# A change to a kernel

A Trainium2 kernel in raw Bass. Each change is traced through the code before it is run; then its result is given, and at the end why.

## The inputs

From the reference program:

~~~python
kernel_name = 'mk_seq_postln_d1_jaxref_r8_c23313'
_drawn_inputs = setup_inputs
def setup_inputs(seed: int=0):
    np.random.seed(seed)
    _w = jnp.asarray
    def _L0_attn_setup():
        import math
        import jax, jax.numpy as jnp
        import numpy as np
        B, C, D = (4, 256, 128)
        DQ = DV = 64
        H = 16
        key = jax.random.key(seed)
        kx, kq, kk, kv, kw = jax.random.split(key, 5)
        x = jax.random.normal(kx, (B, C, D), dtype=jnp.float32)
        Q = jax.random.normal(kq, (DQ, D, H), dtype=jnp.float32) / math.sqrt(D)
        K = jax.random.normal(kk, (DQ, D, H), dtype=jnp.float32) / math.sqrt(D)
        V = jax.random.normal(kv, (DV, D, H), dtype=jnp.float32) / math.sqrt(D)
        W = jax.random.normal(kw, (D, DV, H), dtype=jnp.float32) / math.sqrt(DV)
        return {'x': x, 'Q': Q, 'K': K, 'V': V, 'W': W}
    _L0_attn_in = _L0_attn_setup()
    def _L0_ffn_setup():
        import jax, jax.numpy as jnp
        import numpy as np
        B, T, C, H, E, K = (4, 128, 128, 512, 8, 2)
        key = jax.random.key(seed)
        ks = jax.random.split(key, 5)
        scale = 0.02
        return {'x': jax.random.normal(ks[0], (B, T, C), dtype=jnp.float32), 'Wg': jax.random.normal(ks[1], (C, E), dtype=jnp.float32) * scale, 'W1': jax.random.normal(ks[2], (E, C, H), dtype=jnp.float32) * scale, 'W3': jax.random.normal(ks[3], (E, C, H), dtype=jnp.float32) * scale, 'W2': jax.random.normal(ks[4], (E, H, C), dtype=jnp.float32) * scale}
    _L0_ffn_in = _L0_ffn_setup()
    _d = {'L0_attn_x': _L0_attn_in['x'], 'L0_attn_Q': _L0_attn_in['Q'], 'L0_attn_K': _L0_attn_in['K'], 'L0_attn_V': _L0_attn_in['V'], 'L0_attn_W': _L0_attn_in['W'], 'L0_ffn_Wg': _L0_ffn_in['Wg'], 'L0_ffn_W1': _L0_ffn_in['W1'], 'L0_ffn_W3': _L0_ffn_in['W3'], 'L0_ffn_W2': _L0_ffn_in['W2']}
    _x0 = _d['L0_attn_x']
    _d['L0_attn_x'] = jax.random.normal(jax.random.fold_in(jax.random.key(seed), 1), (32, 256, 128), dtype=_x0.dtype)
    del _x0
    return _d
def setup_inputs(seed=0):
    import zlib
    import numpy as np
    out = dict(_drawn_inputs(seed))
    spreads = {}
    factors = {'L0_attn_Q': 8.0,
     'L0_attn_K': 8.0,
     'L0_ffn_Wg': 7.786,
     'L0_ffn_W1': 6.866,
     'L0_ffn_W3': 6.826,
     'L0_ffn_W2': 6.834}
    for name, (base, spread) in spreads.items():
        noise = np.random.default_rng([zlib.crc32(name.encode()), seed]).standard_normal(out[name].shape)
        drawn = base * np.exp(spread * noise) if base else spread * noise
        out[name] = jnp.asarray(drawn.astype(out[name].dtype))
    for name, factor in factors.items():
        out[name] = (out[name] * factor).astype(out[name].dtype)
    return out
~~~

## The kernel

This version passes the check below. Parts that the changes do not touch are left out, as marked.

~~~python
from contextlib import ExitStack
import concourse.bass as bass
from concourse import mybir
F32 = mybir.dt.float32
F32R = mybir.dt.float32r
BF16 = mybir.dt.bfloat16
I32 = mybir.dt.int32
U32 = mybir.dt.uint32
ALU = mybir.AluOpType
ACT = mybir.ActivationFunctionType
AX = mybir.AxisListType
P = 128
BIG = 1.0e30
EPS = 1e-05
def wait_alone(eng, met, *waits):
    waits = [(s, c if isinstance(c, int) else eng.to_reg(c)) for s, c in waits]
    eng.wait_ge(met, 1)
    for s, c in waits:
        if not isinstance(c, int) or c > 0:
            eng.wait_ge(s, c)
def attention_phase(nc, ctx, keep, xT, x, wq, wk, wv, wz, wg, w1, w3, w2, x1_dram, slot_list):
    NB, C, D = x.shape
    N = NB * C
    E = wg.shape[1]
    F = w1.shape[2]
    GROUPS = 2 * (C // P) * 2
    H, HD = 16, 64
    NP = H // 2
    UC = 8
    TC = C // P
    TRIPS = NB // 2
    SCALE = 1.0 / P
    RAW = 8
    REGION = N
    def sb(name, shape, dt=F32):
        return ctx.enter_context(nc.sbuf_tensor(name, shape, dt))
    def sem(name):
        return ctx.enter_context(nc.semaphore(name))
    w_raw = sb("w_raw", [P, 4, H * HD])
    wq_hi, wq_lo = sb("wq_hi", [P, H * HD], F32R), sb("wq_lo", [P, H * HD], F32R)
    wk_hi, wk_lo = sb("wk_hi", [P, H * HD], F32R), sb("wk_lo", [P, H * HD], F32R)
# ... lines 42 to 44 left out
    xT_lo = [sb(f"xT_lo{i}", [P, C], F32R) for i in range(2)]
    x_res = [sb(f"x_res{i}", [P, TC, D]) for i in range(2)]
    qk_sb = [sb(f"qk_sb{i}", [P, 2 * C]) for i in range(2)]
    nmax = [sb(f"nmax{i}", [P, 2, 2]) for i in range(2)]
    p_sb = [sb(f"p_sb{i}", [P, 2, 384]) for i in range(2)]
    pT_sb = [sb(f"pT_sb{i}", [P, 2, 384]) for i in range(2)]
    u_sb = [sb(f"u_sb{i}", [P, TC, H * D]) for i in range(2)]
    wv_raw, wz_raw = (u_sb[1][0:HD, t].rearrange("v (h d) -> v h d", d=D) for t in range(2))
    rsum = [sb(f"rsum{i}", [P, 2, 2]) for i in range(2)]
    rinv = [sb(f"rinv{i}", [P, 2, 2]) for i in range(2)]
    r_sb = [sb(f"r_sb{i}", [P, TC, D]) for i in range(2)]
    stats = [sb(f"stats{i}", [P, TC, 6]) for i in range(2)]
    mv = [sb(f"mv{i}", [P, TC, 2]) for i in range(2)]
    veps = [sb(f"veps{i}", [P, TC]) for i in range(2)]
    rstd = [sb(f"rstd{i}", [P, TC]) for i in range(2)]
    x1_cur = [sb(f"x1_cur{i}", [P, TC, D]) for i in range(2)]
    x1T_sb = sb("x1T_sb", [P, C])
    wg_sb = sb("wg_sb", [P, E])
    lg = sb("lg", [P, GROUPS // 2, E])
    top = sb("top", [P, 2, GROUPS // 2])
    eq = sb("eq", [P, GROUPS // 2, E])
# ... lines 66 to 80 left out
    region_i = sb("region_i", [P, E], I32)
    tri = sb("tri", [P, P], BF16)
    ones_b = sb("ones_b", [P, P], BF16)
    x1_cen = [sb(f"x1_cen{i}", [P, TC, D]) for i in range(2)]
    neghalf = sb("neghalf", [P, TC])
    eps = sb("eps", [P, TC])
    ident = sb("ident", [P, P])
    mask = sb("mask", [P, 2 * P])
    S = [ctx.enter_context(nc.psum_tensor(f"psS{i}", [P, 2, 512], F32)) for i in range(2)]
    QK = ctx.enter_context(nc.psum_tensor("psQK", [P, 512], F32))
    Z = [ctx.enter_context(nc.psum_tensor(f"psZ{i}", [P, 512], F32)) for i in range(2)]
    M = ctx.enter_context(nc.psum_tensor("psM", [P, 512], F32))
    WVZ = [S[n // 2][:, n % 2] for n in range(4)]
# ... lines 94 to 114 left out
    u_done = sem("u_done")
    u_evac = sem("u_evac")
    r_ready = sem("r_ready")
    bn_done = sem("bn_done")
    stats_done = sem("stats_done")
# ... lines 120 to 122 left out
    x1_ready = sem("x1_ready")
    x1T_done = sem("x1T_done")
    x1T_evac = sem("x1T_evac")
    logits_done = sem("logits_done")
    lg_ready = sem("lg_ready")
    wg_landed = sem("wg_landed")
    route_step = sem("route_step")
# ... lines 130 to 132 left out
    prefix_done = sem("prefix_done")
    place_ready = sem("place_ready")
    entry_ready = sem("entry_ready")
    scattered = sem("scattered")
    entry_next = sem("entry_next")
# ... lines 138 to 146 left out
    def wait(eng, s, count):
        if not isinstance(count, int) or count > 0:
            eng.wait_ge(s, count)
    w_hi, w_lo, count = keep["w_hi"], keep["w_lo"], keep["count"]
    pieces = [(m, e) for m in range(2) for e in range(E)]
    def raw_piece(n):
        n %= RAW
        return w_raw[:, n // 2, (n % 2) * F:(n % 2 + 1) * F]
    class At:
        def __init__(self, i, k, first, last):
            self.i, self.k, self.first, self.last = i, k, first, last
            self.kb, self.hp = k // NP, k % NP
        def pair(self, off):
            return self.i * (2 * NP) + (self.k + off)
        def has(self, off):
            return (not self.first or self.k + off >= 0) and (not self.last or self.k + off < 2 * NP)
        def batch(self, off):
            return self.i * 2 + (self.kb + off)
        def has_batch(self, off):
            return (not self.first or self.kb + off >= 0) and (not self.last or self.kb + off < 2)
        def has_route(self, hp):
            return self.k % (2 * NP) == {7: 7, 2: NP + 2, 3: NP + 3}[hp] and not (self.first and self.k < 2 * NP)
        def trip(self):
            return self.i + (self.k // (2 * NP) - 1)
        def hp_of(self, off):
            return (self.k + off) % NP
        def par(self, off):
            return (self.k + off) % 2
        def bpar(self, off):
            return (self.kb + off) % 2
    def trips(eng, step, tail):
        for k in range(2 * NP):
            step(At(0, k, True, False))
        with eng.Fori(1, TRIPS - 1) as i:
            for k in range(2 * NP):
                step(At(i, k, False, False))
        for k in range(2 * NP + tail):
            step(At(TRIPS - 1, k, False, True))
    DRAIN = NP + 4
    @block.sync
    def _(sp):
        def load_xT(b, j):
            sp.dma_start(xT_raw[j][:], xT[bass.ds(b, 1)].rearrange("b p c -> p (b c)")).then_inc(xt_landed[j], 16)
        load_xT(0, 0)
        for n, w in enumerate((wq, wk)):
            sp.dma_start(w_raw[:, n], w).then_inc(w_landed, 16)
        for dst, w in ((wv_raw, wv), (wz_raw, wz)):
            sp.dma_start(dst, w).then_inc(wvz_landed, 16)
        def load_x(b, j):
            sp.dma_start(x_res[j][:], x[bass.ds(b, 1)].rearrange("b (t p) d -> p (b t) d", p=P)).then_inc(xr_landed[j], 16)
        def step(at):
            if at.hp != 0:
                return
            if at.has_batch(2):
                wait(sp, xt_split, at.batch(1))
                load_xT(at.batch(2), at.bpar(2))
            if at.has_batch(-1):
                wait(sp, x1_ready, at.batch(0))
                sp.dma_start(x1_dram[bass.ds(at.batch(-1), 1)].rearrange("b (t p) d -> p (b t) d", p=P),
                             x1_cur[at.bpar(-1)][:]).then_inc(x1_stored[at.bpar(-1)], 16)
            if at.has_batch(1):
                wait(sp, r_ready, at.batch(0))
                load_x(at.batch(1), at.bpar(1))
        load_x(0, 0)
        load_xT(1, 1)
        sp.dma_start(wg_sb[:], wg).then_inc(wg_landed, 16)
        trips(sp, step, 1 + NP)
        for j in range(2):
            sp.wait_ge(x1_stored[j], 16 * TRIPS)
    @block.gpsimd
    def _(pool):
        nc.gpsimd.memset(ident[:], 0.0).then_inc(consts, 1)
        nc.gpsimd.memset(mask[:], 0.0).then_inc(consts, 1)
        nc.gpsimd.memset(tri[:], 1.0).then_inc(consts, 1)
        nc.gpsimd.memset(ones_b[:], 1.0).then_inc(consts, 1)
        nc.gpsimd.memset(neghalf[:], -0.5).then_inc(consts, 1)
        nc.gpsimd.memset(eps[:], EPS).then_inc(consts, 1)
        pool.wait_ge(consts, 6)
        nc.gpsimd.affine_select(out=ident[:], in_=ident[:], compare_op=ALU.not_equal, fill=1.0, base=0,
                                pattern=[[-1, P]], channel_multiplier=1).then_inc(consts, 1)
        nc.gpsimd.affine_select(out=mask[:, P:], in_=mask[:, P:], compare_op=ALU.is_ge, fill=BIG, base=0,
                                pattern=[[-1, P]], channel_multiplier=1).then_inc(consts, 1)
        nc.gpsimd.affine_select(out=tri[:], in_=tri[:], compare_op=ALU.is_gt, fill=0.0, base=0,
                                pattern=[[1, P]], channel_multiplier=-1).then_inc(consts, 1)
        rows = slot_list.shape[0] // P
# ... lines 232 to 241 left out
        def load_piece(n):
            m, e = pieces[n]
            pool.dma_start(raw_piece(n), (w1, w3)[m][e]).then_inc(f_landed[n % RAW], 16)
        def split_piece(n):
            m, e = pieces[n]
            pool.wait_ge(f_hi_done, n + 1)
            nc.gpsimd.tensor_tensor(w_lo[m][:, e], raw_piece(n), w_hi[m][:, e].bitcast(F32), ALU.subtract).then_inc(f_ready, 1)
            if n + RAW < len(pieces):
                pool.wait_ge(f_ready, n + 1)
                load_piece(n + RAW)
        def scatter(t):
            wait_alone(pool, consts, (entry_ready, t + 1))
            for g in range(GROUPS):
                if g:
                    wait_alone(pool, consts, (scattered, (t * GROUPS + g) * 16))
                nc.gpsimd.indirect_dma_start(out=slot_list, out_offset=bass.IndirectOffsetOnAxis(ap=slot_u[:, g:g + 1], axis=0),
                                             in_=entry[:, g], in_offset=None).then_inc(scattered, 16)
            pool.wait_ge(scattered, (t + 1) * (GROUPS * 16))
            nc.gpsimd.tensor_tensor(entry[:, :, 0:2], entry[:, :, 0:2], entry_step[:], ALU.add).then_inc(entry_next, 1)
        def split(b, j, n_trip):
            pool.wait_ge(xt_landed[j], n_trip)
            wait(pool, qk_done, (b - 1) * NP)
            wait(pool, u_done, (b - 1) * UC)
            pool.wait_ge(xt_hi_done, b + 1)
            nc.gpsimd.tensor_tensor(xT_lo[j][:], xT_raw[j][:], xT_hi[j][:].bitcast(F32), ALU.subtract).then_inc(xt_split, 1)
        def step(at):
            if at.first and 2 * at.k < len(pieces):
                for n in (2 * at.k, 2 * at.k + 1):
                    split_piece(n)
            if at.has_route(3):
                scatter(at.trip())
            if at.hp == NP - 1 and at.has_batch(2):
                split(at.batch(2), at.bpar(2), (at.i + (at.kb + 2) // 2) * 16 + 16)
            if at.hp != 0:
                return
            if at.has_batch(-1):
                j = at.bpar(-1)
                b = at.batch(-1)
                wait(pool, stats_done, b + 1)
                if not (at.first and at.kb < 3):
                    wait(pool, x1_stored[j], at.i * 16 + ((at.kb - 1) // 2) * 16)
                nc.gpsimd.tensor_tensor(veps[j][:], mv[j][:, :, 1], eps[:], ALU.add).then_inc(veps_done, 1)
                pool.wait_ge(veps_done, b + 1)
                nc.gpsimd.tensor_tensor(rstd[j][:], veps[j][:], neghalf[:], ALU.pow).then_inc(rstd_done, 1)
                pool.wait_ge(rstd_done, b + 1)
                nc.gpsimd.tensor_tensor(x1_cen[j][:], r_sb[j][:], mv[j][:, :, 0:1].to_broadcast([P, TC, D]),
                                        ALU.subtract).then_inc(cen_done, 1)
                pool.wait_ge(cen_done, b + 1)
                nc.gpsimd.tensor_tensor(x1_cur[j][:], x1_cen[j][:], rstd[j][:].unsqueeze(2).to_broadcast([P, TC, D]),
                                        ALU.mult).then_inc(x1_ready, 1)
        split(0, 0, 16)
# ... lines 293 to 300 left out
        pool.wait_ge(w2_landed, 16 * E)
        trips(pool, step, DRAIN)
    @block.scalar
    def _(act):
        act.wait_ge(w_landed, 32)
        for n, (hi, s) in enumerate(((wq_hi, -SCALE), (wk_hi, 1.0))):
            nc.scalar.activation(hi[:], w_raw[:, n], ACT.Copy, scale=s).then_inc(w_hi_done, 1)
        def qk_copy(at, off):
            n = at.pair(off)
            act.wait_ge(qk_done, n + 1)
            wait(act, scores_done, n - 1)
            nc.scalar.activation(qk_sb[at.par(off)][:], QK[:], ACT.Copy).then_inc(qk_evac, 1)
        def xt_high(b, j, n_trip):
            act.wait_ge(xt_landed[j], n_trip)
            wait(act, qk_done, (b - 1) * NP)
            wait(act, u_done, (b - 1) * UC)
            nc.scalar.activation(xT_hi[j][:], xT_raw[j][:], ACT.Copy).then_inc(xt_hi_done, 1)
        def u_copy(b, j, c):
            act.wait_ge(u_done, b * UC + (c + 1))
            if c == 0:
                wait(act, z_step, (b - 1) * NP)
            t, quarter = c % 2, c // 2
            nc.scalar.activation(u_sb[j][:, t, quarter * 512:quarter * 512 + 512], M[:], ACT.Copy).then_inc(u_evac, 1)
        def step(at):
            if at.has(0):
                n = at.pair(0)
                j = at.par(0)
                wait(act, pT_done, n - 1)
                wait(act, rinv_done, n - 1)
                for h in range(2):
                    act.wait_ge(max_done, n * 4 + (h * 2 + 2))
                    for c, (o, w) in enumerate(((0, 256), (256, 128))):
                        nc.scalar.activation(p_sb[j][:, h, o:o + w], S[j][:, h, o:o + w], ACT.Exp, bias=nmax[j][:, h, c:c + 1],
                                             scale=-1.0, accum_out=rsum[j][:, h, c:c + 1]).then_inc(p_ready, 1)
            if at.has(1):
                qk_copy(at, 1)
            if at.first and 2 * at.k < len(pieces):
                for n in (2 * at.k, 2 * at.k + 1):
                    m, e = pieces[n]
                    act.wait_ge(f_landed[n % RAW], n // RAW * 16 + 16)
                    nc.scalar.activation(w_hi[m][:, e], raw_piece(n), ACT.Copy).then_inc(f_hi_done, 1)
            if at.hp == 4 and at.has_batch(-1):
                act.wait_ge(x1T_done, at.batch(0))
                wait(act, logits_done, at.batch(-1))
                nc.scalar.activation(x1T_sb[:], M[:, 0:C], ACT.Copy).then_inc(x1T_evac, 1)
            if at.has_route(7):
                act.wait_ge(gap_ready, at.trip() + 1)
                wait(act, entry_ready, at.trip())
                nc.scalar.activation(egap[:], gap[:], ACT.Exp).then_inc(egap_ready, 1)
            if at.hp == NP - 1 and at.has_batch(2):
                xt_high(at.batch(2), at.bpar(2), (at.i + (at.kb + 2) // 2) * 16 + 16)
            if at.has_batch(1):
                u_copy(at.batch(1), at.bpar(1), at.hp)
        xt_high(0, 0, 16)
        qk_copy(At(0, 0, True, False), 0)
        xt_high(1, 1, 16)
        act.wait_ge(wvz_done, 1)
        for q in range(4):
            cols = slice(q * 512, q * 512 + 512)
            nc.scalar.activation(wvz_hi[:, cols], WVZ[q], ACT.Copy, scale=1.0 / H).then_inc(wvz_hi_done, 1)
        for c in range(UC):
            u_copy(0, 0, c)
        trips(act, step, DRAIN)
    @block.vector
    def _(dve):
# ... lines 366 to 369 left out
        def step(at):
            if at.has(0):
                n = at.pair(0)
                j = at.par(0)
                wait_alone(dve, consts, (scores_done, n + 1), (p_ready, (n - 1) * 4))
                for h in range(2):
                    for c, (o, w) in enumerate(((0, 256), (256, 128))):
                        s_ap = S[j][:, h, o:o + w]
                        nc.vector.tensor_tensor_reduce(out=s_ap, in0=s_ap, in1=mask[:, 2 * P - w:], scale=1.0, scalar=3.0e38,
                                                       op0=ALU.add, op1=ALU.min, accum_out=nmax[j][:, h, c:c + 1]).then_inc(max_done, 1)
            if at.has(-1):
                n = at.pair(-1)
                j = at.par(-1)
                dve.wait_ge(pT_done, n + 1)
                wait(dve, z_step, n - 1)
                nc.vector.tensor_copy(pT_sb[j][:], S[j][:, :, 0:384]).then_inc(pT_evac, 1)
            if at.has(0):
                n = at.pair(0)
                j = at.par(0)
                dve.wait_ge(p_ready, n * 4 + 4)
                nc.vector.reciprocal(rinv[j][:], rsum[j][:]).then_inc(rinv_done, 1)
                dve.wait_ge(rinv_done, n + 1)
                for h in range(2):
                    for c, (o, w) in enumerate(((0, 256), (256, 128))):
                        p = p_sb[j][:, h, o:o + w]
                        last = nc.vector.tensor_scalar(p, p, rinv[j][:, h, c:c + 1], None, ALU.mult)
                last.then_inc(p_scaled, 1)
            if at.hp == 2 and at.has_batch(-1):
                b, j = at.batch(-1), at.bpar(-1)
                dve.wait_ge(z_step, at.batch(0) * NP)
                dve.wait_ge(xr_landed[j], (at.i + (at.kb - 1) // 2) * 16 + 16)
                wait(dve, x1_ready, b - 1)
                nc.vector.tensor_tensor(r_sb[j][:], Z[j][:, 0:TC * D].rearrange("p (t d) -> p t d", t=TC), x_res[j][:],
                                        ALU.add).then_inc(r_ready, 1)
                dve.wait_ge(r_ready, b + 1)
                for t in range(TC):
                    last = nc.vector.bn_stats(stats[j][:, t], r_sb[j][:, t])
                last.then_inc(bn_done, 1)
                wait_alone(dve, consts, (bn_done, b + 1))
                for t in range(TC):
                    last = nc.vector.bn_aggr(mv[j][:, t], stats[j][:, t])
                last.then_inc(stats_done, 1)
            if at.hp == 5 and at.has_batch(-1):
                jt = at.bpar(-1) * TC
                dve.wait_ge(logits_done, at.batch(0))
                nc.vector.tensor_copy(lg[:, jt:jt + TC], M[:, 0:TC * E].rearrange("p (t e) -> p t e", e=E)).then_inc(lg_ready, 1)
            if at.has_route(7):
                choose(at.trip())
            if at.has_route(2):
                assign(at.trip())
        T4 = GROUPS // 2
        STEPS = 16
        def choose(t):
            n = [0]
            def link(ins):
                n[0] += 1
                ins.then_inc(route_step, 1)
                dve.wait_ge(route_step, t * STEPS + n[0])
            def first_of(values, c):
                link(nc.vector.tensor_reduce(top[:, c], values[:], AX.X, ALU.max))
                link(nc.vector.tensor_tensor(eq[:], values[:], top[:, c].unsqueeze(2).to_broadcast([P, T4, E]), ALU.is_equal))
                link(nc.vector.tensor_tensor(lg2[:] if c else eq[:], eq[:], desc[:], ALU.mult))
                link(nc.vector.tensor_reduce(rank[:], (lg2 if c else eq)[:], AX.X, ALU.max))
                link(nc.vector.tensor_tensor(onehot[:, :, c], (lg2 if c else eq)[:],
                                             rank[:].unsqueeze(2).to_broadcast([P, T4, E]), ALU.is_equal))
            dve.wait_ge(lg_ready, t * 2 + 2)
            wait(dve, place_ready, t)
            first_of(lg, 0)
            link(nc.vector.scalar_tensor_tensor(out=lg2[:], in0=onehot[:, :, 0], scalar=-BIG, in1=lg[:], op0=ALU.mult, op1=ALU.add))
            first_of(lg2, 1)
            nc.vector.tensor_copy(onehot_b[:], onehot[:]).then_inc(onehot_ready, 1)
            wait(dve, egap_ready, t)
            nc.vector.tensor_tensor(gap[:], top[:, 1], top[:, 0], ALU.subtract).then_inc(gap_ready, 1)
            assert n[0] == 11
        def assign(t):
            n = [11]
            def link(ins):
                n[0] += 1
                ins.then_inc(route_step, 1)
                dve.wait_ge(route_step, t * STEPS + n[0])
            counts = M[:, 0:(GROUPS + 1) * E].rearrange("p (g e) -> p g e", e=E)
            dve.wait_ge(prefix_done, t + 1)
            wait(dve, entry_next, t)
            link(nc.vector.tensor_tensor(place[:], counts[:, 0:GROUPS], count[:].unsqueeze(1).to_broadcast([P, GROUPS, E]), ALU.add))
            link(nc.vector.tensor_tensor(place[:], place[:], onehot[:].rearrange("p t c e -> p (t c) e"), ALU.mult))
            nc.vector.tensor_tensor(count[:], count[:], counts[:, GROUPS], ALU.add).then_inc(place_ready, 1)
            link(nc.vector.tensor_reduce(slot_f[:], place[:], AX.X, ALU.add))
            nc.vector.tensor_copy(slot_u[:], slot_f[:])
            dve.wait_ge(egap_ready, t + 1)
            link(nc.vector.tensor_scalar(egap1[:], egap[:], 1.0, None, ALU.add))
            w = entry[:].rearrange("p (t c) w -> p t c w", c=2)[:, :, :, 2].bitcast(F32)
            link(nc.vector.reciprocal(w[:, :, 0], egap1[:]))
            nc.vector.tensor_tensor(w[:, :, 1], w[:, :, 0], egap[:], ALU.mult).then_inc(entry_ready, 1)
            assert n[0] == STEPS
# ... lines 464 to 471 left out
        dve.wait_ge(route_init, 7)
        trips(dve, step, DRAIN)
    @block.tensor
    def _(pe):
        def project(at, off):
            n = at.pair(off)
            cols = slice(at.hp_of(off) * P, at.hp_of(off) * P + P)
            b_off = (at.k + off) // NP - at.kb
            if at.hp_of(off) == 0:
                pe.wait_ge(xt_split, at.batch(b_off) + 1)
            wait(pe, qk_evac, n)
            j = at.bpar(b_off)
            for o, hi, lo in ((0, wq_hi, wq_lo), (C, wk_hi, wk_lo)):
                out = QK[:, o:o + C]
                nc.tensor.matmul(out, hi[:, cols], xT_hi[j][:], start=True, stop=False)
                nc.tensor.matmul(out, lo[:, cols], xT_hi[j][:], start=False, stop=False)
                last = nc.tensor.matmul(out, hi[:, cols], xT_lo[j][:], start=False, stop=True)
            last.then_inc(qk_done, 1)
        def scores(at):
            n = at.pair(0)
            j = at.par(0)
            wait(pe, pT_evac, n - 1)
            pe.wait_ge(qk_evac, n + 1)
            for o, q0, nk in ((0, P, 2 * P), (2 * P, 0, P)):
                for h in range(2):
                    r = slice(h * HD, h * HD + HD)
                    last = nc.tensor.matmul(S[j][:, h, o:o + nk], qk_sb[j][r, q0:q0 + P], qk_sb[j][r, C:C + nk], start=True, stop=True)
            last.then_inc(scores_done, 1)
        def transpose_p(at, off):
            n = at.pair(off)
            j = at.par(off)
            pe.wait_ge(p_scaled, n + 1)
            for h in range(2):
                for c in range(3):
                    last = nc.tensor.transpose(S[j][:, h, c * P:c * P + P], p_sb[j][:, h, c * P:c * P + P], ident[:])
            last.then_inc(pT_done, 1)
        def values(at, off):
            n = at.pair(off)
            j = at.par(off)
            hp = at.hp_of(off)
            b_off = (at.k + off) // NP - at.kb
            b = at.batch(b_off)
            jb = at.bpar(b_off)
            wait_u = hp % 2 == 0
            if wait_u:
                pe.wait_ge(u_evac, b * UC + (hp + 2))
            if hp == 0:
                wait(pe, r_ready, b - 1)
            pe.wait_ge(pT_evac, n + 1)
            for h in range(2):
                cols = slice((2 * hp + h) * D, (2 * hp + h + 1) * D)
                for t, block, tu in ((0, 2, 0), (1, 0, 0), (1, 1, 1)):
                    last = nc.tensor.matmul(Z[jb][:, t * D:t * D + D], pT_sb[j][:, h, block * P:block * P + P],
                                            u_sb[jb][:, tu, cols], start=(hp == 0 and h == 0 and t == 0),
                                            stop=(hp == NP - 1 and h == 1), skip_group_check=True)
            last.then_inc(z_step, 1)
        def u_chunk(b, j, c):
            wait(pe, u_evac, b * UC + c)
            pe.wait_ge(xt_split, b + 1)
            t, quarter = c % 2, c // 2
            cols = slice(quarter * 512, quarter * 512 + 512)
            rows = slice(t * P, t * P + P)
            nc.tensor.matmul(M[:], xT_hi[j][:, rows], wvz_hi[:, cols], start=True, stop=False)
            nc.tensor.matmul(M[:], xT_lo[j][:, rows], wvz_hi[:, cols], start=False, stop=False)
            nc.tensor.matmul(M[:], xT_hi[j][:, rows], wvz_lo[:, cols], start=False, stop=True).then_inc(u_done, 1)
        def step(at):
            if at.has(0):
                scores(at)
            if at.has(1):
                project(at, 1)
            b, hp = at.batch(0), at.hp
            def m_free():
                if at.has_batch(1):
                    pe.wait_ge(u_evac, at.batch(1) * UC + hp)
                elif at.has_batch(0):
                    pe.wait_ge(u_evac, at.batch(1) * UC)
            if hp == 4 and at.has_batch(-1):
                pe.wait_ge(x1_ready, b)
                m_free()
                j = at.bpar(-1)
                for t in range(TC):
                    last = nc.tensor.transpose(M[:, t * P:t * P + P], x1_cur[j][:, t], ident[:])
                last.then_inc(x1T_done, 1)
            if hp == 5 and at.has_batch(-1):
                pe.wait_ge(x1T_evac, b)
                m_free()
                for t in range(TC):
                    last = nc.tensor.matmul(M[:, t * E:t * E + E], x1T_sb[:, t * P:t * P + P], wg_sb[:], start=True, stop=True)
                last.then_inc(logits_done, 1)
            if at.has_route(2):
                pe.wait_ge(onehot_ready, at.trip() + 1)
                m_free()
                oh = onehot_b[:].rearrange("p t c e -> p (t c) e")
                nc.tensor.matmul(M[:, 0:GROUPS * E], tri[:], oh.rearrange("p g e -> p (g e)"), start=True, stop=False,
                                 skip_group_check=True)
                for g in range(GROUPS):
                    last = nc.tensor.matmul(M[:, (g + 1) * E:(GROUPS + 1) * E].rearrange("p (g e) -> p g e", e=E), ones_b[:],
                                            oh[:, g:g + 1].to_broadcast([P, GROUPS - g, E]), start=False,
                                            stop=(g == GROUPS - 1), skip_group_check=True)
                last.then_inc(prefix_done, 1)
            if at.has(-1):
                transpose_p(at, -1)
            if at.has(-2):
                values(at, -2)
            if at.has_batch(1):
                if hp == 4 and at.has_batch(-1):
                    pe.wait_ge(x1T_evac, b)
                if hp == 5 and at.has_batch(-1):
                    pe.wait_ge(lg_ready, b)
                if at.has_route(2):
                    pe.wait_ge(place_ready, at.trip() + 1)
                u_chunk(at.batch(1), at.bpar(1), hp)
        pe.wait_ge(consts, 9)
        pe.wait_ge(wvz_landed, 32)
        for h in range(H):
            last = nc.tensor.matmul(WVZ[h // 4][:, h % 4 * D:h % 4 * D + D], wv_raw[:, h], wz_raw[:, h], start=True, stop=True)
        last.then_inc(wvz_done, 1)
        pe.wait_ge(w_ready, 2)
        pe.wait_ge(wg_landed, 16)
        project(At(0, 0, True, False), 0)
        pe.wait_ge(w_ready, 6)
        for c in range(UC):
            u_chunk(0, 0, c)
        trips(pe, step, DRAIN)
def experts_phase(nc, ctx, keep, x1, slot_list, y):
    w1_hi, w3_hi = keep["w_hi"]
# ... lines 598 to 600 left out
    E, F = w1_hi.shape[1:]
    N = x1.shape[0] * x1.shape[1]
    D = x1.shape[2]
    A = F // P
    REGION = N
    RING = 8
    LAG = 6
    TILES = 2 * N // P + E
    TRIPS = TILES // RING
    assert TRIPS * RING == TILES
    def sb(name, shape, dt=F32):
        return ctx.enter_context(nc.sbuf_tensor(name, shape, dt))
    def ps(name):
        return ctx.enter_context(nc.psum_tensor(name, [P, 512], F32))
    def sem(name):
        return ctx.enter_context(nc.semaphore(name))
    ident = sb("ident2", [P, P])
    base_i = sb("base_i", [P, E], I32)
    slot_i = sb("slot_i", [P, TILES, E], I32)
# ... lines 620 to 643 left out
    XT, HT, YO = ps("psXT"), ps("psHT"), ps("psYO")
# ... lines 645 to 662 left out
    def wait(eng, s, value):
        if not isinstance(value, int) or value > 0:
            eng.wait_ge(s, value)
    class At:
        def __init__(self, i, k, first, last):
            self.i, self.k, self.first, self.last = i, k, first, last
        def tile(self, off):
            return self.i * RING + (self.k + off)
        def has(self, off):
            return (not self.first or self.k + off >= 0) and (not self.last or self.k + off < RING)
        def ring(self, off, n=RING):
            return (self.k + off) % n
        def use(self, off):
            return self.i + (self.k + off) // RING
    def trips(eng, step, tail=RING):
        for k in range(RING):
            step(At(0, k, True, False))
        for k in range(RING):
            step(At(1, k, False, False))
        with eng.Fori(2, TRIPS - 1) as i:
            for k in range(RING):
                step(At(i, k, False, False))
        for k in range(RING + tail):
            step(At(TRIPS - 1, k, False, True))
    @block.sync
    def _(sp):
        def load_slots(at, off):
            r = at.ring(off)
            wait(sp, y_stored, (at.tile(off) - RING + 1) * 16)
            row = sp.value_load(table[0:1, 0, bass.ds(at.tile(off), 1)], min_val=0, max_val=E * REGION)
            sp.dma_start(entry[r][:], slot_list[bass.ds(row, P)]).then_inc(slots_landed[r], 16)
        sp.wait_ge(table_ready, 1)
        trips(sp, lambda at: at.has(0) and load_slots(at, 0), 0)
    @block.gpsimd
    def _(pool):
        nc.gpsimd.memset(ident[:], 0.0).then_inc(consts, 1)
        pool.wait_ge(consts, 1)
        nc.gpsimd.affine_select(out=ident[:], in_=ident[:], compare_op=ALU.not_equal, fill=1.0, base=0,
                                pattern=[[-1, P]], channel_multiplier=1).then_inc(consts, 1)
        nc.gpsimd.iota(base_i[:], pattern=[[REGION, E]], base=0, channel_multiplier=0).then_inc(iotas, 1)
        nc.gpsimd.iota(slot_i[:], pattern=[[1, TILES], [0, E]], base=0, channel_multiplier=0).then_inc(iotas, 1)
        def step(at):
            if at.has(0):
                r = at.ring(0)
                wait_alone(pool, consts, (slots_landed[r], at.use(0) * 16 + 16), (xT_done, at.tile(0) - RING + 1))
                nc.gpsimd.indirect_dma_start(out=xg[r][:], out_offset=None, in_=x1.rearrange("b c d -> (b c) d"),
                                             in_offset=bass.IndirectOffsetOnAxis(ap=entry[r][:, 0:1], axis=0)
                                             ).then_inc(x_gathered[r], 16)
            if at.has(-LAG):
                r = at.ring(-LAG)
                wait_alone(pool, consts, (y_ready, at.tile(1 - LAG)), (y_stored, at.tile(-LAG) * 16))
                nc.gpsimd.indirect_dma_start(out=y, out_offset=bass.IndirectOffsetOnAxis(ap=entry[r][:, 1:2], axis=0),
                                             in_=y_sb[r][:], in_offset=None).then_inc(y_stored, 16)
        trips(pool, step)
        pool.wait_ge(y_stored, TILES * 16)
    @block.scalar
    def _(act):
        def x_high(at, off):
            act.wait_ge(xT_done, at.tile(off + 1))
            wait(act, up_done, at.tile(off) - RING + 1)
            nc.scalar.activation(xg_hi[at.ring(off)][:], XT[:, 0:P], ACT.Copy).then_inc(xT_hi_done, 1)
        def step(at):
            if at.has(0):
                j = at.ring(0, 2)
                act.wait_ge(up_done, at.tile(1))
                wait(act, hid_ready, at.tile(-1))
                nc.scalar.activation(gate[j][:], H1[j][:], ACT.Silu).then_inc(gate_done, 1)
            if at.has(2):
                x_high(at, 2)
            if at.has(-2):
                act.wait_ge(down_done, at.tile(-1))
                wait(act, y_stored, (at.tile(-2) - RING + 1) * 16)
                r = at.ring(-2)
                nc.scalar.activation(y_sb[r][:], YO[:, 0:D], ACT.Copy, scale=entry[r][:, 2:3].bitcast(F32)).then_inc(y_ready, 1)
            if at.has(-1):
                j = at.ring(-1, 2)
                act.wait_ge(hidT_done, at.tile(0))
                wait(act, down_done, at.tile(-2))
                nc.scalar.activation(hidT_sb[j][:], HT[:], ACT.Copy).then_inc(hidT_evac, 1)
        for n in range(2):
            x_high(At(0, n, True, False), 0)
        trips(act, step)
    @block.vector
    def _(dve):
        n = [0]
        def link(ins):
            n[0] += 1
            ins.then_inc(table_step, 1)
            dve.wait_ge(table_step, n[0])
        dve.wait_ge(iotas, 2)
        link(nc.vector.tensor_copy(base_f[:], base_i[:]))
        link(nc.vector.tensor_tensor(used[:], count[:], base_f[:], ALU.subtract))
        link(nc.vector.tensor_scalar(used_i[:], used[:], float(P - 1), None, ALU.add))
        link(nc.vector.tensor_scalar(tiles_i[:], used_i[:], 7, None, ALU.logical_shift_right))
        link(nc.vector.tensor_copy(tiles[:], tiles_i[:]))
        link(nc.vector.tensor_copy(upto[0][:], tiles[:]))
        for k, d in enumerate((1, 2, 4)):
            a, b = upto[k % 2], upto[(k + 1) % 2]
            nc.vector.tensor_copy(b[:, 0:d], a[:, 0:d])
            link(nc.vector.tensor_tensor(b[:, d:E], a[:, d:E], a[:, 0:E - d], ALU.add))
        total = upto[1]
        link(nc.vector.tensor_scalar(jump[:], tiles[:], -float(P), float(REGION), ALU.mult, ALU.add))
        link(nc.vector.tensor_copy(slot_n[:], slot_i[:]))
        link(nc.vector.tensor_tensor(past[:], slot_n[:], total[:].unsqueeze(1).to_broadcast([P, TILES, E]), ALU.is_ge))
        nc.vector.tensor_reduce(expert_f[:], past[:], AX.X, ALU.add)
        link(nc.vector.tensor_tensor(past_j[:], past[:], jump[:].unsqueeze(1).to_broadcast([P, TILES, E]), ALU.mult))
        link(nc.vector.tensor_reduce(row_f[:], past_j[:], AX.X, ALU.add))
        link(nc.vector.scalar_tensor_tensor(out=row_g[:], in0=slot_n[:, :, 0], scalar=float(P), in1=row_f[:], op0=ALU.mult, op1=ALU.add))
        nc.vector.tensor_scalar(table[:, 0], row_g[:], float(E * REGION), None, ALU.min)
        nc.vector.tensor_scalar(table[:, 1], expert_f[:], float(E - 1), None, ALU.min).then_inc(table_ready, 1)
        def x_low(at, off):
            r = at.ring(off)
            dve.wait_ge(xT_hi_done, at.tile(off + 1))
            nc.vector.tensor_tensor(xg_lo[r][:], XT[:, 0:P], xg_hi[r][:].bitcast(F32), ALU.subtract).then_inc(xT_split, 1)
        def step(at):
            if at.has(0):
                j = at.ring(0, 2)
                dve.wait_ge(gate_done, at.tile(1))
                wait(dve, hidT_done, at.tile(-1))
                nc.vector.tensor_tensor(hid[j][:], H3[j][:], gate[j][:], ALU.mult).then_inc(hid_ready, 1)
            if at.has(2):
                x_low(at, 2)
        for k in range(2):
            x_low(At(0, k, True, False), 0)
        trips(dve, step)
    @block.tensor
    def _(pe):
        def transpose_x(at, off):
            r = at.ring(off)
            pe.wait_ge(x_gathered[r], at.use(off) * 16 + 16)
            wait(pe, xT_split, at.tile(off))
            nc.tensor.transpose(XT[:, 0:P], xg[r][:], ident[:]).then_inc(xT_done, 1)
        def expert(at, off):
            return pe.value_load(table[0:1, 1, bass.ds(at.tile(off), 1)], min_val=0, max_val=E - 1)
        def up(at):
            j, r = at.ring(0, 2), at.ring(0)
            e = bass.ds(expert(at, 0), 1)
            pe.wait_ge(xT_split, at.tile(1))
            wait(pe, hid_ready, at.tile(-1))
            for out, hi, lo in ((H1[j], w1_hi, w1_lo), (H3[j], w3_hi, w3_lo)):
                w_h, w_l = (w[:, e].rearrange("p e f -> p (e f)") for w in (hi, lo))
                nc.tensor.matmul(out[:], xg_hi[r][:], w_h, start=True, stop=False)
                nc.tensor.matmul(out[:], xg_lo[r][:], w_h, start=False, stop=False)
                last = nc.tensor.matmul(out[:], xg_hi[r][:], w_l, start=False, stop=True)
            last.then_inc(up_done, 1)
        def transpose_hid(at, off):
            j = at.ring(off, 2)
            pe.wait_ge(hid_ready, at.tile(off + 1))
            wait(pe, hidT_evac, at.tile(off))
            for a in range(A):
                last = nc.tensor.transpose(HT[:, a * P:a * P + P], hid[j][:, a * P:a * P + P], ident[:])
            last.then_inc(hidT_done, 1)
        def down(at, off):
            j = at.ring(off, 2)
            e = bass.ds(expert(at, off), 1)
            pe.wait_ge(hidT_evac, at.tile(off + 1))
            wait(pe, y_ready, at.tile(off))
            w = w2[:, e].rearrange("p e f -> p (e f)")
            for a in range(A):
                last = nc.tensor.matmul(YO[:, 0:D], hidT_sb[j][:, a * P:a * P + P], w[:, a * D:a * D + D],
                                        start=(a == 0), stop=(a == A - 1))
            last.then_inc(down_done, 1)
        def step(at):
            if at.has(0):
                up(at)
            if at.has(2):
                transpose_x(at, 2)
            if at.has(-2):
                down(at, -2)
            if at.has(-1):
                transpose_hid(at, -1)
        pe.wait_ge(consts, 2)
        pe.wait_ge(table_ready, 1)
        for k in range(2):
            transpose_x(At(0, k, True, False), 0)
        trips(pe, step)
def finish_phase(nc, ctx, x1, y, out):
    NB, C, D = x1.shape
    N = NB * C
    TB = 4
    STEPS = N // (P * TB)
    def sb(name, shape, dt=F32):
        return ctx.enter_context(nc.sbuf_tensor(name, shape, dt))
    def sem(name):
        return ctx.enter_context(nc.semaphore(name))
    R = 4
# ... lines 849 to 873 left out
    def rows(a, n):
        return a[n * P * TB:(n + 1) * P * TB].rearrange("(t p) d -> p t d", p=P)
    xf, of = (a.rearrange("b c d -> (b c) d") for a in (x1, out))
    @block.sync
    def _(sp):
        for n in range(STEPS):
            r = n % R
            if n >= R:
                sp.wait_ge(sum2, n - R + 1)
            sp.dma_start(xa[r][:], rows(xf, n)).then_inc(landed[r], 16)
            sp.dma_start(ya[r][:], rows(y, n)).then_inc(landed[r], 16)
            sp.dma_start(yb[r][:], rows(y[N:2 * N], n)).then_inc(landed[r], 16)
    @block.vector
    def _(dve):
        def shift(n):
            j = n % 2
            dve.wait_ge(rs_done, n + 1)
            nc.vector.scalar_tensor_tensor(out=nm[j][:], in0=mv[j][:, :, 0], scalar=-1.0, in1=rs[j][:], op0=ALU.mult,
                                           op1=ALU.mult).then_inc(nm_done, 1)
        for n in range(STEPS):
            r, j = n % R, n % 2
            dve.wait_ge(landed[r], n // R * 48 + 48)
            nc.vector.tensor_tensor(s1[j][:], xa[r][:], ya[r][:], ALU.add).then_inc(sum1, 1)
            if n:
                shift(n - 1)
            dve.wait_ge(sum1, n + 1)
            if n >= 2:
                dve.wait_ge(o_ready, n - 1)
            nc.vector.tensor_tensor(s2[j][:], s1[j][:], yb[r][:], ALU.add).then_inc(sum2, 1)
            dve.wait_ge(sum2, n + 1)
            for t in range(TB):
                last = nc.vector.bn_stats(st[j][:, t], s2[j][:, t])
            last.then_inc(st_done, 1)
            dve.wait_ge(st_done, n + 1)
            for t in range(TB):
                last = nc.vector.bn_aggr(mv[j][:, t], st[j][:, t])
            last.then_inc(mv_done, 1)
        shift(STEPS - 1)
    @block.gpsimd
    def _(pool):
        nc.gpsimd.memset(neghalf[:], -0.5).then_inc(consts, 1)
        nc.gpsimd.memset(eps[:], EPS).then_inc(consts, 1)
        pool.wait_ge(consts, 2)
        for n in range(STEPS):
            j = n % 2
            pool.wait_ge(mv_done, n + 1)
            nc.gpsimd.tensor_tensor(ve[j][:], mv[j][:, :, 1], eps[:], ALU.add).then_inc(ve_done, 1)
            pool.wait_ge(ve_done, n + 1)
            nc.gpsimd.tensor_tensor(rs[j][:], ve[j][:], neghalf[:], ALU.pow).then_inc(rs_done, 1)
    @block.scalar
    def _(act):
        for n in range(STEPS):
            r, j = n % R, n % 2
            act.wait_ge(nm_done, n + 1)
            if n >= R:
                act.wait_ge(stored[r], n // R * 16)
            for t in range(TB):
                last = nc.scalar.activation(o[r][:, t], s2[j][:, t], ACT.Identity, bias=nm[j][:, t:t + 1], scale=rs[j][:, t:t + 1])
            last.then_inc(o_ready, 1)
            act.wait_ge(o_ready, n + 1)
            act.dma_start(rows(of, n), o[r][:]).then_inc(stored[r], 16)
        for r in range(R):
            act.wait_ge(stored[r], (STEPS - 1 - r) // R * 16 + 16)
def program(nc, xT, x, wq, wk, wv, wz, wg, w1, w3, w2, out):
    NB, C, D = x.shape
    N = NB * C
    E, _, F = w1.shape
    x1 = nc.dram_tensor("x1", [NB, C, D], F32).ap()
    slot_list = nc.dram_tensor("slot_list", [E * N + P, 3], U32).ap()
    y = nc.dram_tensor("y", [2 * N + E * N + P, D], F32).ap()
    with ExitStack() as ctx:
        def sb(name, shape, dt=F32):
            return ctx.enter_context(nc.sbuf_tensor(name, shape, dt))
# ... lines 947 to 958 left out
def kernel(**inputs):
# ... lines 960 to 978 left out
    for name, a in lay.items():
        a = _np.ascontiguousarray(a)
        arrays[f"in_{name}"] = a
        args.append(nc.dram_tensor(f"in_{name}", a.shape, _mybir.dt.from_np(a.dtype), kind="ExternalInput").ap())
    out = nc.dram_tensor("out_0", x.shape, _mybir.dt.float32, kind="ExternalOutput").ap()
# ... lines 984 to 987 left out
~~~

## The check

Each version is built for the chip and then run in the instruction-level simulator with its race detector on. The run must end, and the outputs must be finite and agree with the reference within bounds. A version can fail by a data race, a semaphore race, a deadlock, NaN or inf, wrong values, a read of memory that it has not written, or a refusal by the build. The simulator fills memory that was never written with NaN and refuses most reads of bytes that still belong to an earlier tile. The race detector takes semaphore waits and drains, with what follows from them, as order. Queue order serves between TensorE's matmuls and transposes, except in the row-tile case below; on another engine it does not order a compute instruction's write after an earlier compute instruction's read, whatever the distance. It also counts as data races, when nothing orders them, two engines on one PSUM bank and 32-partition quadrant, reads included; two matmuls from different row tiles of one tiling mode into one bank and quadrant; and two Pool instructions in which different Q7 cores both read or both write the same 16 partitions, the cores being counted from each operand's start partition. A wait on an engine's compute instruction covers its earlier compute instructions. Most reads of SBUF or PSUM bytes last written under another tensor's name are refused, padding included.

## Change 1, to the kernel above

~~~diff
--- before.py
+++ after.py
@@ -26,6 +26,8 @@
     GROUPS = 2 * (C // P) * 2
     H, HD = 16, 64
     NP = H // 2
+    CHOOSE, ASSIGN, SCATTER = 7, NP + 3, NP + 4
+    U_LAG = 2
     UC = 8
     TC = C // P
     TRIPS = NB // 2
@@ -164,8 +166,13 @@
             return self.i * 2 + (self.kb + off)
         def has_batch(self, off):
             return (not self.first or self.kb + off >= 0) and (not self.last or self.kb + off < 2)
+        def u_piece(self):
+            off = 1 if self.hp >= U_LAG else 0
+            if self.has_batch(off) and not (self.first and self.kb + off == 0):
+                return off, (self.hp - U_LAG) % UC
+            return None
         def has_route(self, hp):
-            return self.k % (2 * NP) == {7: 7, 2: NP + 2, 3: NP + 3}[hp] and not (self.first and self.k < 2 * NP)
+            return self.k % (2 * NP) == hp and not (self.first and self.k < 2 * NP)
         def trip(self):
             return self.i + (self.k // (2 * NP) - 1)
         def hp_of(self, off):
@@ -182,7 +189,7 @@
                 step(At(i, k, False, False))
         for k in range(2 * NP + tail):
             step(At(TRIPS - 1, k, False, True))
-    DRAIN = NP + 4
+    DRAIN = NP + 5
     @block.sync
     def _(sp):
         def load_xT(b, j):
@@ -268,7 +275,7 @@
             if at.first and 2 * at.k < len(pieces):
                 for n in (2 * at.k, 2 * at.k + 1):
                     split_piece(n)
-            if at.has_route(3):
+            if at.has_route(SCATTER):
                 scatter(at.trip())
             if at.hp == NP - 1 and at.has_batch(2):
                 split(at.batch(2), at.bpar(2), (at.i + (at.kb + 2) // 2) * 16 + 16)
@@ -342,15 +349,16 @@
             if at.hp == 4 and at.has_batch(-1):
                 act.wait_ge(x1T_done, at.batch(0))
                 wait(act, logits_done, at.batch(-1))
-                nc.scalar.activation(x1T_sb[:], M[:, 0:C], ACT.Copy).then_inc(x1T_evac, 1)
-            if at.has_route(7):
+                nc.scalar.activation(x1T_sb[:], Z[at.bpar(-1)][:, 0:C], ACT.Copy).then_inc(x1T_evac, 1)
+            if at.has_route(CHOOSE):
                 act.wait_ge(gap_ready, at.trip() + 1)
                 wait(act, entry_ready, at.trip())
                 nc.scalar.activation(egap[:], gap[:], ACT.Exp).then_inc(egap_ready, 1)
             if at.hp == NP - 1 and at.has_batch(2):
                 xt_high(at.batch(2), at.bpar(2), (at.i + (at.kb + 2) // 2) * 16 + 16)
-            if at.has_batch(1):
-                u_copy(at.batch(1), at.bpar(1), at.hp)
+            if at.u_piece():
+                off, c = at.u_piece()
+                u_copy(at.batch(off), at.bpar(off), c)
         xt_high(0, 0, 16)
         qk_copy(At(0, 0, True, False), 0)
         xt_high(1, 1, 16)
@@ -412,11 +420,11 @@
             if at.hp == 5 and at.has_batch(-1):
                 jt = at.bpar(-1) * TC
                 dve.wait_ge(logits_done, at.batch(0))
-                nc.vector.tensor_copy(lg[:, jt:jt + TC], M[:, 0:TC * E].rearrange("p (t e) -> p t e", e=E)).then_inc(lg_ready, 1)
-            if at.has_route(7):
+                nc.vector.tensor_copy(lg[:, jt:jt + TC], Z[at.bpar(-1)][:, 0:TC * E].rearrange("p (t e) -> p t e", e=E)).then_inc(lg_ready, 1)
+            if at.has_route(CHOOSE):
                 choose(at.trip())
-            if at.has_route(2):
-                assign(at.trip())
+            if at.has_route(ASSIGN):
+                assign(at.trip(), Z[at.bpar(-1)])
         T4 = GROUPS // 2
         STEPS = 16
         def choose(t):
@@ -441,13 +449,13 @@
             wait(dve, egap_ready, t)
             nc.vector.tensor_tensor(gap[:], top[:, 1], top[:, 0], ALU.subtract).then_inc(gap_ready, 1)
             assert n[0] == 11
-        def assign(t):
+        def assign(t, prefix):
             n = [11]
             def link(ins):
                 n[0] += 1
                 ins.then_inc(route_step, 1)
                 dve.wait_ge(route_step, t * STEPS + n[0])
-            counts = M[:, 0:(GROUPS + 1) * E].rearrange("p (g e) -> p g e", e=E)
+            counts = prefix[:, 0:(GROUPS + 1) * E].rearrange("p (g e) -> p g e", e=E)
             dve.wait_ge(prefix_done, t + 1)
             wait(dve, entry_next, t)
             link(nc.vector.tensor_tensor(place[:], counts[:, 0:GROUPS], count[:].unsqueeze(1).to_broadcast([P, GROUPS, E]), ALU.add))
@@ -540,32 +548,27 @@
             if at.has(1):
                 project(at, 1)
             b, hp = at.batch(0), at.hp
-            def m_free():
-                if at.has_batch(1):
-                    pe.wait_ge(u_evac, at.batch(1) * UC + hp)
-                elif at.has_batch(0):
-                    pe.wait_ge(u_evac, at.batch(1) * UC)
+            aux = Z[at.bpar(-1)]
             if hp == 4 and at.has_batch(-1):
                 pe.wait_ge(x1_ready, b)
-                m_free()
                 j = at.bpar(-1)
                 for t in range(TC):
-                    last = nc.tensor.transpose(M[:, t * P:t * P + P], x1_cur[j][:, t], ident[:])
+                    last = nc.tensor.transpose(aux[:, t * P:t * P + P], x1_cur[j][:, t], ident[:])
                 last.then_inc(x1T_done, 1)
             if hp == 5 and at.has_batch(-1):
                 pe.wait_ge(x1T_evac, b)
-                m_free()
                 for t in range(TC):
-                    last = nc.tensor.matmul(M[:, t * E:t * E + E], x1T_sb[:, t * P:t * P + P], wg_sb[:], start=True, stop=True)
+                    last = nc.tensor.matmul(aux[:, t * E:t * E + E], x1T_sb[:, t * P:t * P + P], wg_sb[:], start=True, stop=True)
                 last.then_inc(logits_done, 1)
-            if at.has_route(2):
+            if at.has_route(ASSIGN):
                 pe.wait_ge(onehot_ready, at.trip() + 1)
-                m_free()
+                if at.has_batch(-1):
+                    pe.wait_ge(r_ready, b)
                 oh = onehot_b[:].rearrange("p t c e -> p (t c) e")
-                nc.tensor.matmul(M[:, 0:GROUPS * E], tri[:], oh.rearrange("p g e -> p (g e)"), start=True, stop=False,
+                nc.tensor.matmul(aux[:, 0:GROUPS * E], tri[:], oh.rearrange("p g e -> p (g e)"), start=True, stop=False,
                                  skip_group_check=True)
                 for g in range(GROUPS):
-                    last = nc.tensor.matmul(M[:, (g + 1) * E:(GROUPS + 1) * E].rearrange("p (g e) -> p g e", e=E), ones_b[:],
+                    last = nc.tensor.matmul(aux[:, (g + 1) * E:(GROUPS + 1) * E].rearrange("p (g e) -> p g e", e=E), ones_b[:],
                                             oh[:, g:g + 1].to_broadcast([P, GROUPS - g, E]), start=False,
                                             stop=(g == GROUPS - 1), skip_group_check=True)
                 last.then_inc(prefix_done, 1)
@@ -573,14 +576,9 @@
                 transpose_p(at, -1)
             if at.has(-2):
                 values(at, -2)
-            if at.has_batch(1):
-                if hp == 4 and at.has_batch(-1):
-                    pe.wait_ge(x1T_evac, b)
-                if hp == 5 and at.has_batch(-1):
-                    pe.wait_ge(lg_ready, b)
-                if at.has_route(2):
-                    pe.wait_ge(place_ready, at.trip() + 1)
-                u_chunk(at.batch(1), at.bpar(1), hp)
+            if at.u_piece():
+                off, c = at.u_piece()
+                u_chunk(at.batch(off), at.bpar(off), c)
         pe.wait_ge(consts, 9)
         pe.wait_ge(wvz_landed, 32)
         for h in range(H):
~~~

### Trace

1. Hunks in order.
 - Constants CHOOSE=7, ASSIGN=NP+3=11, SCATTER=NP+4=12 and U_LAG=2 are added.
 - `u_piece` picks which batch and chunk of the value projection a step handles. `has_route` takes the raw step number.
 - DRAIN goes from 12 to 13.
 - Pool: the scatter moves from k%16=11 to 12.
 - ACT: `x1T_sb` is copied from `Z[at.bpar(-1)]` instead of M, and `u_copy` follows `u_piece`.
 - DVE: `lg` is read from Z, and `assign` moves from 10 to 11 and reads its prefix from Z.
 - PE: the x1 transposes, logits and prefix matmuls go to `aux = Z[at.bpar(-1)]`. `m_free` is gone. The waits on `x1T_evac`, `lg_ready` and `place_ready` before `u_chunk` are gone, and a wait `r_ready >= b` is added before the prefix.

2. Sizes: NB=32, NP=8, TRIPS=16, UC=8, TC=2, E=8, GROUPS=8. Each Z tensor is [P,512] fp32, one full bank over all four quadrants. The transposes write columns 0..255, the logits 0..15 and the prefix 0..71. All fit.

3. Does `u_piece` cover each chunk once?
 - First trip, k=0,1: off=0 and kb+off=0, so None; the prologue did batch 0.
 - First trip, k=2..7: batch 1, chunks 0..5. At k=8,9, off=0 gives batch 1, chunks (0-2)%8=6 and 7. At k=10..15: batch 2, chunks 0..5.
 - Trip 1, k=0,1: batch 2, chunks 6 and 7.
 - Last trip: k=2..7 is batch 31 chunks 0..5, and k=8,9 is chunks 6 and 7. For k=10..15, kb+off=2, so None; beyond that kb is 2 or 3, also None.
 Batches 1..31 are covered in order, so `u_done` and `u_evac` counts stay equal to b*8+c+1.

4. Is `u_sb` safe? `u_copy(b, j, 0)` waits `z_step >= (b-1)*8`, the values of batches up to b-2. The last of those is issued at PE step (b-1)*8+1, and chunk 0 of batch b is now at step (b-1)*8+2, so no cycle arises. Readers: values of batch b, hp=0, run at step 8b+2 waiting `u_evac >= 8b+2`, and the last chunk is step 8b+1. Closed by `pe.wait_ge(u_evac, b * UC + (hp + 2))`.

5. Is xT_hi/xT_lo overwritten while later chunks still read it? Batch b+2 is split at step 8b+7 after `wait(act, u_done, (b - 1) * UC)` with argument b+2, that is u_done >= 8(b+1). Chunk 7 of batch b is at step 8b+1. Pool's `split` has the same wait. Both hold.

6. M is now used only by `u_chunk` and `u_copy`. `wait(pe, u_evac, b * UC + c)` orders each overwrite after the copy before it. The removed `m_free` and the waits before `u_chunk` protected M from the other users; M no longer needs them. Whether Z needs any equivalent is examined below.

7. Does the x1 transpose meet the r evacuation in Z? At PE step 8b+4 it targets Z[(b-1)%2]. DVE reads that bank for `r_sb` at its step 8b+2. The transpose waits `x1_ready >= b`, which follows `cen_done`, `stats_done`, `bn_done`, `r_ready`. Ordered. The logits at 8b+5 wait `x1T_evac >= b`, after the ACT copy.

8. Does the next batch's `values` meet the `lg` copy? Values of batch b+1 use the same bank, first at PE step 8b+10. By then `scores` has waited for a `pT_evac` from DVE step 8b+9, later in the DVE queue than the `lg` copy at step 8b+5; a wait on an engine's compute instruction covers its earlier compute instructions. The `start=True` of hp=0, h=0, t=0 clears the written bits over the whole bank, as the Trainium skill's PSUM page states for `first_mm`, so leftovers do not accumulate. Closed.

9. Prefix entry: trip i>=1, k=11, kb=1, so aux=Z[0], the bank of batch 2i. `pe.wait_ge(r_ready, b)` with b=2i+1 means batch 2i is evacuated. Its values ended at step 9, before this on PE. In the drain, k=27: `has_batch(-1)` is false and aux=Z[0]. The last readers there were at k=10..13, and `onehot_ready` from `choose` at k=23 is later on DVE. Ordered.

10. Prefix exit: what orders the next write to Z[0] after DVE has read the prefix? The next write is one step on, at k=12 (hp=4, kb=1, aux=Z[0] again): `nc.tensor.transpose(aux[:, t * P:t * P + P], x1_cur[j][:, t], ident[:])`, columns 0..255. The readers are in `assign` at the end of DVE step 11: `counts[:, 0:GROUPS]` for `place`, then `counts[:, GROUPS]` for `count`, whose completion raises `place_ready`. PE no longer waits on `place_ready`.

11. Take trip 1 (base 16) and list the PE waits between `prefix_done` and that transpose.
 - k=11: `transpose_p` of pair 26 waits `p_scaled >= 27`, from DVE step 10. `values` of pair 25 waits `pT_evac >= 26`, DVE step 10. `u_chunk` chunk 1 waits on `u_evac` from ACT step 10 and on `xt_split` from Pool step 7.
 - k=12: `scores` of pair 28 waits `pT_evac >= 27`. That is the copy of pair 26 in DVE step 11, issued before `assign` in the same step. It also waits `qk_evac >= 29`, ACT step 11.
 - `project` of pair 29 waits `qk_evac >= 29` too.
 - Then `x1_ready >= 3`, followed by the transpose.

12. Could ACT or Pool carry the missing order? ACT at step 11 has waited `max_done` of pair 27, raised at the start of DVE step 11, and `rinv_done >= 26`; both precede `assign`. Its `qk_copy` adds only `qk_done` and `scores_done`. Pool's `x1_ready` for batch 2 waits `stats_done >= 3`, raised at DVE step 10. Its `x1_stored` wait concerns an older store, and its scatter for this route (k=12) comes later in its queue than the x1 work (k=8). No path passes through the `assign` reads.

13. So after the prefix, nothing makes the transposes wait for DVE's two reads: PE writes Z[0] in the same bank and quadrants, over the same columns, with no order. The PSUM page says the chip does not arbitrate such access. TensorE's queue order ties prefix to transpose, not transpose to DVE. The first trip has no route (`first and k < 16`), so trip 1 meets it first, and every trip up to the last repeats it.

14. Other places: `assign` at k=11 waits `prefix_done`, which PE raises after DVE steps 7 and 10, so no cycle. The scatter at k=12 waits `entry_ready`, raised at DVE step 11. The drain reaches k=28, which covers the last scatter. `choose` waits `place_ready` before reusing its route buffers. No deadlock and no count error appear.

15. Weighing: the chunk schedule, u and xT reuse and Z handovers are ordered except one. The unordered pair in steps 10 to 13 exists on every schedule by semaphore order. Overwritten counts, hence wrong slots, are only a possible later consequence. The forecast is a data race on the psZ0 bank between PE's x1 transpose and DVE's prefix reads, in trip 1.

Verdict before the run: it fails with a data race (chance of passing: 4 in 100).

### Result

The version failed with a data race.

~~~text
PsumBankConflict: PSUM bank conflict (core 0): PE WRITE(psZ0) and the earlier DVE READ(psZ0) both use PSUM bank 5, partitions 0-31, and nothing orders them: the earlier instruction is DVE instruction #430 and engine PE is only synchronized with DVE instructions through #424.
Prior Instruction I-2079 : DVE TensorTensor wait:S[entry_next]>=R[DVE_tmp_1778] out=[dt.float32@place_set:[[64, 128], [1, 64]]] in=[dt.float32@psZ0_set:[[512, 128], [1, 64]], dt.float32@count_set:[[8, 128], [0, 8], [1, 8]]] op=AluOpType.add  update:S[route_step]++1
Current Instruction I-3663 :  PE Matmult wait:S[x1_ready]>=R[PE_tmp_3210] out=[dt.float32@psZ0_set:[[512, 128], [1, 128]]] in=[dt.float32@ident_set:[[128, 128], [1, 128]], dt.float32@x1_cur0_set:[[256, 128], [1, 128]]] start_tensor_calc=True stop_tensor_calc=True is_transpose=True tile_size=(128, 128) tile_position=(0, 0) 
~~~

## Trying a fix

Steps 10 to 13 found this fault. DVE #430 is the `place` read of `psZ0` in `assign`, and the PE write waiting on `x1_ready` is the transpose at k=12. PE is synchronized only through DVE #424. The transpose needs `place_ready`, which covers both prefix reads.

~~~diff
--- before.py
+++ after.py
@@ -552,4 +552,6 @@
             if hp == 4 and at.has_batch(-1):
                 pe.wait_ge(x1_ready, b)
+                if at.has_route(ASSIGN + 1):
+                    pe.wait_ge(place_ready, at.trip() + 1)
                 j = at.bpar(-1)
                 for t in range(TC):
~~~

`place_ready` is raised by the second prefix read, so waiting for it also covers the first. At k=12 `trip()` equals its value at k=11, so the count is right, and trip 0 skips the wait. `assign` needs only PE work through step 11 and an earlier scatter before that increment, so no cycle arises. The other Z handovers appear ordered by existing waits; the remaining risk is a hidden hazard of the moved chunk schedule. Chance of passing: 93 in 100.

The patched version passed the check.

The run confirms that the patched version passes the check; it was not run on a chip. The patch cures the fault: the wait stands directly before the next writer of Z[0]. It gives up the overlap of that PE work, and of what queues behind it, with `assign` up to the `count` add. The forecast's "needs only PE work through step 11 and an earlier scatter" is false: DVE reaches `assign` after `dve.wait_ge(p_ready, n * 4 + 4)`, an ACT increment, still without a cycle.

## Why change 1 failed

The rule that decides the case is the check's: two engines on one PSUM bank and 32-partition quadrant, reads included, are a data race when nothing orders them. For the chip, the Trainium skill's PSUM page says that a TensorE write that overlaps a VectorE read in one bank and quadrant raises a collision, and the read mostly returns wrong data. In the earlier kernel the prefix lay in M, and `pe.wait_ge(place_ready, at.trip() + 1)` stood before the `u_chunk` that wrote M next; in the last trip, where no `u_chunk` followed, the `pT_evac` wait of `scores` two steps later ordered the next M write after `assign`. The change removed the `place_ready` wait with the move to Z and put `assign` only one step before the next writer, too late for that `pT_evac` wait to cover it.

On a chip. The fault is exposed whenever the two accesses overlap; wrong counts would then give wrong slots. Not run on a chip.

The trace in hindsight. The forecast of the trace was right. Step 10 asked the deciding question, and steps 11 to 13 decided it: none of the listed waits passes through the reads in `assign`. These steps hold. The patched version shows that the other handovers (steps 3 to 9 and 14) satisfy the simulator's check; it settles nothing about the chip. The run named no second fault.

To carry over. When scratch results move from one PSUM bank to another, list every removed wait that marked the end of their readers, and check that the next writer of the new bank is ordered after the last reader: by its increment, here `place_ready`, or by a wait, direct or through other engines, that reaches a later compute instruction or drain of the reader's engine. Waits that reach only earlier instructions of that engine do not serve.
